# A change to a kernel

A Trainium2 kernel in raw Bass. Each change is traced through the code before it is run; then its result is given, and at the end why.

## The inputs

From the reference program:

~~~python
kernel_name = 'mk_cond_seq_d1_seqx_r4_6f64ac'
~~~

The reference program's inputs, by name, type and shape:

~~~text
x: float32 [64, 64, 256]
itok_B_0_2: int32 [64]
L0_cond_w1_nr: float32 [256, 256]
L0_cond_b1_nr: float32 [256]
L0_cond_w2_nr: float32 [256, 256]
L0_cond_b2_nr: float32 [256]
L0_cond_w1_tsr: float32 [256, 256]
L0_cond_b1_tsr: float32 [256]
L0_cond_w2_tsr: float32 [256, 256]
L0_cond_b2_tsr: float32 [256]
L0_cond_w1_sr: float32 [256, 512]
L0_cond_b1_sr: float32 [512]
L0_cond_w2_sr: float32 [512, 256]
L0_cond_b2_sr: float32 [256]
L0_cond_w3_sr: float32 [256, 256]
L0_cond_b3_sr: float32 [256]
L0_cond_gamma: float32 [256]
L0_cond_beta: float32 [256]
~~~

## The kernel

This version passes the check below. Parts that the changes do not touch are left out, as marked.

~~~python
from contextlib import ExitStack
import concourse.bass as bass
from concourse import mybir
ALU = mybir.AluOpType
ACT = mybir.ActivationFunctionType
AX = mybir.AxisListType
F32 = mybir.dt.float32
F32R = mybir.dt.float32r
I32 = mybir.dt.int32
U32 = mybir.dt.uint32
P = 128
EPS = 1e-5
NONE, SR, TSR, NR, HALF_TSR, HALF_NR, EMPTY = range(7)
ROUTES = 4
def build_cond_mlp(nc, x, cond, w1_nr, b1_nr, w2_nr, b2_nr, w1_tsr, b1_tsr, w2_tsr, b2_tsr,
                   w1_sr, b1_sr, w2_sr, b2_sr, w3_sr, b3_sr, gamma, beta, out):
    B, T, H = x.shape
    KT = H // P
    HT = w1_sr.shape[1] // P
    PER = 512 // T
    TT = PER * T // P
    ROWS = P // PER
    SLOTS = B // PER + ROUTES - 2
    GROUPS = SLOTS + 1
    MIN_GROUPS = B // PER
    NROWS = B * ROWS
    PLACES = SLOTS * PER
    POOL_TT = TT - 1
    HPER, HTT, HROWS = PER // 2, TT // 2, 2 * ROWS
    HNROWS = B * HROWS
    FAR = 1024.0
    assert KT == 2 and HT == 4 and TT * ROWS == T and TT == 4 and B % PER == 0
    with ExitStack() as ctx:
        def sb(name, shape, dt=F32):
            return ctx.enter_context(nc.sbuf_tensor(name, shape, dt))
        def sem(name):
            return ctx.enter_context(nc.semaphore(name))
# ... lines 38 to 42 left out
        w2_lo = sb("w2_lo", [P, HT, H], F32R)
        wf_raw = sb("wf_raw", [P, ROUTES - 1, KT, H])
        wf_hi = sb("wf_hi", [P, ROUTES * KT * H], F32R)
        wf_lo = sb("wf_lo", [P, ROUTES * KT * H], F32R)
        bias_rows = sb("bias_rows", [16, P])
        bias_cols = sb("bias_cols", [P, 16])
        bf_raw = sb("bf_raw", [2, ROUTES * H])
        bf_round = sb("bf_round", [2, ROUTES * H], F32R)
        bf_parts = sb("bf_parts", [P, ROUTES * H], F32R)
        bias_b = sb("bias_b", [P, ROUTES * H])
        minus_row = sb("minus_row", [2, 1])
        ones2 = sb("ones2", [P, P], F32R)
        gamma_b = sb("gamma_b", [P, H])
        beta_b = sb("beta_b", [P, H])
        ident = sb("ident", [P, P])
        ident_r = sb("ident_r", [P, P], F32R)
        half = sb("half", [P, TT])
        warm = sb("warm", [1, 1])
        warm_x = sb("warm_x", [P, 512], F32R)
        cond_col = sb("cond_col", [B, 1], I32)
        key = sb("key", [B, 1])
        route_id = sb("route_id", [B, ROUTES])
        own = sb("own", [B, ROUTES])
        before = sb("before", [B, ROUTES])
        tri = sb("tri", [B, B])
        ones_b = sb("ones_b", [B, B])
        steps_of = sb("steps_of", [B, ROUTES, PER])
        over = sb("over", [B, ROUTES, PER])
        over_before = sb("over_before", [B, ROUTES, PER])
        cnt = sb("cnt", [B, ROUTES])
        tsr_far = sb("tsr_far", [B, 1])
        past_tsr = sb("past_tsr", [B, PER])
        over_nr = sb("over_nr", [B, PER])
        nr_slack = sb("nr_slack", [B, 1])
        kinds = sb("kinds", [B, ROUTES + 2])
        own_kind = sb("own_kind", [B, ROUTES])
        own_full = sb("own_full", [B, 1])
        half_place = sb("half_place", [B, 1])
        half_row_place = sb("half_row_place", [B, P])
        half_row_val = sb("half_row_val", [B, P])
        half_row_at = sb("half_row_at", [B, P])
        half_load_idx = sb("half_load_idx", [P, 1], I32)
        near = sb("near", [B, 1])
        base = sb("base", [B, 1])
        rank_of = sb("rank_of", [B, ROUTES])
        rank = sb("rank", [B, 1])
        full = sb("full", [B, PER])
        passed = sb("passed", [B, 2, PER])
        nth = sb("nth", [B, 1])
        in_place = sb("in_place", [B, 1])
        slot_id = sb("slot_id", [B, GROUPS])
        in_slot = sb("in_slot", [B, SLOTS])
        row_place = sb("row_place", [B, P])
        row_val = sb("row_val", [B, P])
        row_at = sb("row_at", [B, P])
        load_idx = sb("load_idx", [P, SLOTS], I32)
        store_idx = sb("store_idx", [P, SLOTS], I32)
        place_id = sb("place_id", [B, PLACES])
        seq_ones = sb("seq_ones", [B, 2])
        place = sb("place", [B, 1])
        at_place = sb("at_place", [B, PLACES + HPER])
        place_tab = sb("place_tab", [1, 2, PLACES + HPER], I32)
        zeros = sb("zeros", [1, ROUTES + 2])
        ends = sb("ends", [1, ROUTES + 2])
        ended = sb("ended", [1, GROUPS, ROUTES + 2])
        cls_f = sb("cls_f", [1, GROUPS])
        cls_tab = sb("cls_tab", [1, GROUPS], I32)
        xs = [sb(f"xs{s}", [P, TT, H]) for s in range(SLOTS)]
        xs_half = sb("xs_half", [P, HTT, H])
        x_hi = [sb(f"x_hi{p}", [P, KT, 512], F32R) for p in range(2)]
        x_lo = [sb(f"x_lo{p}", [P, KT, 512], F32R) for p in range(2)]
        h_hi = sb("h_hi", [P, HT, 512], F32R)
        h_lo = sb("h_lo", [P, HT, 512], F32R)
        f_hi = [sb(f"f_hi{p}", [P, KT, 512], F32R) for p in range(2)]
        f_lo = [sb(f"f_lo{p}", [P, KT, 512], F32R) for p in range(2)]
        stats = sb("stats", [P, TT, 6])
        neg_mean = sb("neg_mean", [P, GROUPS, TT])
        var_eps = sb("var_eps", [P, GROUPS, TT])
        rstd = sb("rstd", [P, GROUPS, TT])
        shift = sb("shift", [P, SLOTS, TT])
        def psum(name, banks):
            return ctx.enter_context(nc.psum_tensor(name, [P, banks, 512], F32))
        ps_x = psum("ps_x", KT)
        ps_a = [psum(f"ps_a{m}", 1) for m in range(2)]
        ps_b = psum("ps_b", 1)
        ps_f = psum("ps_f", 2)
        ps_z = psum("ps_z", 1)
        cond_in = sem("cond_in")
        w_in = [sem(f"w_in{i}") for i in range(7)]
        rows_in = sem("rows_in")
        bf_in = sem("bf_in")
        bias_in = sem("bias_in")
        seeded = sem("seeded")
        bcast_in = sem("bcast_in")
        consts = sem("consts")
        pool_step = sem("pool_step")
        zeroed = sem("zeroed")
        dve_step = sem("dve_step")
        own_done = sem("own_done")
        counts_ps = sem("counts_ps")
        place_done = sem("place_done")
        rows_ps = sem("rows_ps")
        load_idx_done = sem("load_idx_done")
        store_idx_done = sem("store_idx_done")
        at_place_done = sem("at_place_done")
        places_ps = sem("places_ps")
        place_tab_done = sem("place_tab_done")
        tab_done = sem("tab_done")
        rows_t = sem("rows_t")
        bias_done = sem("bias_done")
        bf_rounded = sem("bf_rounded")
        bf_done = sem("bf_done")
        w_hi_done = sem("w_hi_done")
        wf_hi_done = sem("wf_hi_done")
        w_lo_done = sem("w_lo_done")
        wf_lo_done = sem("wf_lo_done")
        ident_done = sem("ident_done")
        x_loaded = [sem(f"x_loaded{s}") for s in range(SLOTS)]
        half_loaded = sem("half_loaded")
        half_place_done = sem("half_place_done")
        half_rows_ps = sem("half_rows_ps")
        half_idx_done = sem("half_idx_done")
        xT_ready = sem("xT_ready")
        x_hi_done = sem("x_hi_done")
        x_lo_done = sem("x_lo_done")
        mm_ready = sem("mm_ready")
        gelu_done = sem("gelu_done")
        low_done = sem("low_done")
        f_ready = sem("f_ready")
        y_done = sem("y_done")
        u_next = sem("u_next")
        u_last = sem("u_last")
        bn_done = sem("bn_done")
        agg_step = sem("agg_step")
        mv_done = sem("mv_done")
        rstd_step = sem("rstd_step")
        rstd_done = sem("rstd_done")
        z_done = sem("z_done")
        gam_pool, gam_dve = sem("gam_pool"), sem("gam_dve")
        o_pool, o_dve = sem("o_pool"), sem("o_dve")
        stored_next = sem("stored_next")
        stored_half = sem("stored_half")
        stored = [sem(f"stored{s}") for s in range(GROUPS)]
        ORDER_CONSTS, CONSTS = 10, 17
        WARM = 10
        EARLY = 3
        HID = 6
        SHORT, SHORT_STEP = (4, 6), (4, 2)
        def w_part(raw, src, hi, lo):
            return raw, src.rearrange("(k p) n -> p k n", p=P), hi, lo
        def w1_part(lo, hi, src):
            return w_part(w1_raw[:, :, lo:hi], src, w1_hi[:, :, lo:hi], w1_lo[:, :, lo:hi])
        def wf_part(n, route, src):
            cols = slice(route * KT * H, (route + 1) * KT * H)
            return w_part(wf_raw[:, n], src, wf_hi[:, cols].rearrange("p (k n) -> p k n", k=KT),
                          wf_lo[:, cols].rearrange("p (k n) -> p k n", k=KT))
        W_L1 = [w1_part(0, 512, w1_sr), w_part(w2_raw[:, :, :], w2_sr, w2_hi[:, :, :], w2_lo[:, :, :]),
                w1_part(512, 768, w1_tsr), w1_part(768, 1024, w1_nr)]
        W_F = [wf_part(0, SR, w3_sr), wf_part(1, TSR, w2_tsr), wf_part(2, NR, w2_nr)]
        L1_COL = {SR: 0, TSR: 512, NR: 768}
        L1_WAIT = {SR: 1, TSR: 3, NR: 4}
        def upto_x(g):
            return g + 2
        counts_pt = ps_a[0][0:B, 0, 0:ROUTES]
        ranks_pt = ps_a[0][0:B, 0, ROUTES:2 * ROUTES]
        rows_pt = ps_b[:, 0, 0:SLOTS]
        bias_pt = ps_a[1][:, 0, 0:16]
        places_pt = ps_z[0:1, 0, 0:2 * (PLACES + HPER)].rearrange("p (a n) -> p a n", a=2)
        half_rows_pt = ps_z[:, 0, 2 * (PLACES + HPER):2 * (PLACES + HPER) + 1]
        block = ctx.enter_context(nc.Block())
        def spread(row, tiles):
            return row[:, :].rearrange("p (a h) -> p a h", a=1).broadcast_to([P, tiles, H])
        def load_classes(eng, name):
            regs = [eng.alloc_register(f"{name}{s}") for s in range(GROUPS)]
            eng.load(regs, cls_tab[0:1, 0:GROUPS])
            return [eng.snap(r, min_val=0, max_val=EMPTY) for r in regs]
        def load_places(eng, regs, row, first, hi):
            eng.load(regs, place_tab[0:1, row, first:first + len(regs)])
            return [eng.snap(r, min_val=0, max_val=hi) for r in regs]
        def store_part(eng, seq_regs, taken_regs, g, first):
            eng.wait_ge(place_tab_done, 1)
            taken = load_places(eng, taken_regs, 1, g * PER + first, 1)
            seqs = load_places(eng, seq_regs, 0, g * PER + first, B - 1)
            eng.wait_ge(o_pool, g + 1)
            eng.wait_ge(o_dve, 2 * (g + 1))
            for j in range(PER // 2):
                rows = slice((first + j) * ROWS, (first + j + 1) * ROWS)
                eng.dma_start(out[bass.ds(seqs[j], 1), :, :].rearrange("a (q t) h -> (a q) t h", t=TT),
                              xs[g][rows, :, :], cond=(taken[j] > 0)).then_inc(stored_next, 16)
        def store_half_part(eng, seq_regs, taken_regs, g, first):
            eng.wait_ge(place_tab_done, 1)
            taken = load_places(eng, taken_regs[0:HPER // 2], 1, PLACES + first, 1)
            seqs = load_places(eng, seq_regs[0:HPER // 2], 0, PLACES + first, B - 1)
            eng.wait_ge(o_dve, 2 * (g + 1))
            for j in range(HPER // 2):
                rows = slice((first + j) * HROWS, (first + j + 1) * HROWS)
                eng.dma_start(out[bass.ds(seqs[j], 1), :, :].rearrange("a (q t) h -> (a q) t h", t=HTT),
                              xs_half[rows, :, :], cond=(taken[j] > 0)).then_inc(stored_half, 16)
        def each_step(eng, cls, step, half, finish):
            def end(s):
                with eng.If(cls[s] < EMPTY):
                    half(s)
                with eng.Else():
                    finish(s - 1)
            for s in range(SLOTS + 1):
                if s < MIN_GROUPS:
                    step(s)
                elif s < SLOTS:
                    with eng.If(cls[s] > NR):
                        if s == MIN_GROUPS:
                            end(s)
                        else:
                            with eng.If(cls[s - 1] < HALF_TSR):
                                end(s)
                            with eng.Else():
                                pass
                    with eng.Else():
                        step(s)
                else:
                    with eng.If(cls[s - 1] < HALF_TSR):
                        end(s)
                    with eng.Else():
                        pass
        def if_next(eng, cls, s, part, half_part):
            n = s + 1
            if n < MIN_GROUPS:
                part(n)
            elif n < SLOTS:
                with eng.If(cls[n] < HALF_TSR):
                    part(n)
                with eng.Else():
                    with eng.If(cls[n] < EMPTY):
                        half_part(n)
                    with eng.Else():
                        pass
            elif n == SLOTS:
                with eng.If(cls[n] < EMPTY):
                    half_part(n)
                with eng.Else():
                    pass
        @block.sync
        def _(sp):
            sp.dma_start(cond_col[:, :], cond.rearrange("(b a) -> b a", a=1)).then_inc(cond_in, 16)
            for i in (0, 1):
                sp.dma_start(W_L1[i][0], W_L1[i][1]).then_inc(w_in[i], 16)
            sp.dma_start(W_F[0][0], W_F[0][1]).then_inc(w_in[4], 16)
            sp.wait_ge(zeroed, 2)
            for r, b in ((SR, b3_sr), (TSR, b2_tsr), (NR, b2_nr)):
                sp.dma_start(bf_raw[:, r * H:(r + 1) * H], b.rearrange("(a n) -> a n", a=1).broadcast_to([2, H])
                             ).then_inc(bf_in, 16)
            for dst, b in ((gamma_b, gamma), (beta_b, beta)):
                sp.dma_start(dst[:, :], b.rearrange("(a n) -> a n", a=1).broadcast_to([P, H])
                             ).then_inc(bcast_in, 16)
            sp.wait_ge(x_loaded[0], 16)
            for i in (2, 3):
                sp.dma_start(W_L1[i][0], W_L1[i][1]).then_inc(w_in[i], 16)
            for i in (1, 2):
                sp.dma_start(W_F[i][0], W_F[i][1]).then_inc(w_in[4 + i], 16)
            for r, b in ((SR, b3_sr), (TSR, b2_tsr), (NR, b2_nr)):
                sp.dma_start(bias_b[:, r * H:(r + 1) * H], b.rearrange("(a n) -> a n", a=1).broadcast_to([P, H])
                             ).then_inc(bias_in, 16)
            sp.wait_ge(tab_done, 1)
            cls = load_classes(sp, "sp_cls")
            seq_regs = [sp.alloc_register(f"sp_seq{j}") for j in range(PER // 2)]
            taken_regs = [sp.alloc_register(f"sp_taken{j}") for j in range(PER // 2)]
            def sp_finish(g):
                store_part(sp, seq_regs, taken_regs, g - 1, 0)
                for s in range(g + 1):
                    if s != g - 1:
                        sp.wait_ge(stored[s], 16)
                sp.wait_ge(stored_next, 16 * PER)
            def sp_half(g):
                store_half_part(sp, seq_regs, taken_regs, g, 0)
                for s in range(g):
                    sp.wait_ge(stored[s], 16)
                sp.wait_ge(stored_half, 16 * HPER)
            each_step(sp, cls, lambda s: None, sp_half, sp_finish)
        @block.gpsimd
        def _(pool):
            nc.gpsimd.iota(route_id[:, :], [[-1, ROUTES]], base=NR, channel_multiplier=0,
                           allow_small_or_imprecise_dtypes=True).then_inc(consts, 1)
            nc.gpsimd.memset(ones_b[:, :], 1.0).then_inc(consts, 1)
            nc.gpsimd.memset(tri[:, :], 1.0).then_inc(pool_step, 1)
            nc.gpsimd.memset(bias_rows[:, :], 0.0).then_inc(zeroed, 1)
            pool.wait_ge(pool_step, 1)
            nc.gpsimd.affine_select(out=tri[:, :], in_=tri[:, :], compare_op=ALU.is_ge, fill=0.0,
                                    base=-1, pattern=[[1, B]], channel_multiplier=-1).then_inc(consts, 1)
            for first, n, base_at in ((0, TSR, 0), (TSR, 1, HPER), (NR, ROUTES - NR, 0)):
                nc.gpsimd.iota(steps_of[:, first:first + n, :], [[0, n], [PER, PER]], base=base_at,
                               channel_multiplier=0, allow_small_or_imprecise_dtypes=True).then_inc(consts, 1)
            nc.gpsimd.iota(full[:, :], [[PER, PER]], base=PER, channel_multiplier=0,
                           allow_small_or_imprecise_dtypes=True).then_inc(consts, 1)
            nc.gpsimd.iota(slot_id[:, :], [[1, GROUPS]], base=0, channel_multiplier=0,
                           allow_small_or_imprecise_dtypes=True).then_inc(consts, 1)
            nc.gpsimd.iota(row_place[:, :], [[1, PER], [0, ROWS]], base=0, channel_multiplier=0,
                           allow_small_or_imprecise_dtypes=True).then_inc(consts, 1)
            nc.gpsimd.iota(row_val[:, :], [[0, PER], [1, ROWS]], base=-NROWS, channel_multiplier=ROWS,
                           allow_small_or_imprecise_dtypes=True).then_inc(consts, 1)
            nc.gpsimd.iota(minus_row[:, :], [[0, 1]], base=0, channel_multiplier=-1,
                           allow_small_or_imprecise_dtypes=True).then_inc(consts, 1)
            nc.gpsimd.memset(ident[:, :], 0.0).then_inc(pool_step, 1)
            pool.wait_ge(pool_step, 2)
            nc.gpsimd.affine_select(out=ident[:, :], in_=ident[:, :], compare_op=ALU.not_equal, fill=1.0,
                                    base=0, pattern=[[-1, P]], channel_multiplier=1).then_inc(consts, 1)
            nc.gpsimd.memset(bf_raw[:, NONE * H:(NONE + 1) * H], 0.0).then_inc(zeroed, 1)
            nc.gpsimd.memset(bias_b[:, NONE * H:(NONE + 1) * H], 0.0).then_inc(zeroed, 1)
            nc.gpsimd.iota(place_id[:, :], [[1, PLACES]], base=0, channel_multiplier=0,
                           allow_small_or_imprecise_dtypes=True).then_inc(consts, 1)
            nc.gpsimd.iota(seq_ones[:, 0:1], [[0, 1]], base=0, channel_multiplier=1,
                           allow_small_or_imprecise_dtypes=True).then_inc(consts, 1)
            nc.gpsimd.memset(seq_ones[:, 1:2], 1.0).then_inc(consts, 1)
            nc.gpsimd.iota(half_row_place[:, :], [[1, HPER], [0, HROWS]], base=0, channel_multiplier=0,
                           allow_small_or_imprecise_dtypes=True).then_inc(consts, 1)
            nc.gpsimd.iota(half_row_val[:, :], [[0, HPER], [1, HROWS]], base=-HNROWS, channel_multiplier=HROWS,
                           allow_small_or_imprecise_dtypes=True).then_inc(consts, 1)
            nc.gpsimd.memset(half[:, :], -0.5).then_inc(pool_step, 1)
            x_rows = x.rearrange("b (q t) h -> (b q) (t h)", t=TT)
            out_rows = out.rearrange("b (q t) h -> (b q) (t h)", t=TT)
            half_x_rows = x.rearrange("b (q t) h -> (b q) (t h)", t=HTT)
            def gather(s):
                nc.gpsimd.indirect_dma_start(
                    out=xs[s][:, :, :].rearrange("p t h -> p (t h)"), out_offset=None, in_=x_rows,
                    in_offset=bass.IndirectOffsetOnAxis(ap=load_idx[:, s:s + 1], axis=0)
                ).then_inc(x_loaded[s], 16)
            pool.wait_ge(load_idx_done, 1)
            for s in range(EARLY):
                gather(s)
            none = slice(NONE * KT * H, (NONE + 1) * KT * H)
            for w in (wf_hi, wf_lo):
                nc.gpsimd.memset(w[:, none].bitcast(F32), 0.0).then_inc(wf_lo_done, 1)
            for i, (raw, _, hi, lo) in enumerate(W_F):
                pool.wait_ge(wf_hi_done, i + 1)
                nc.gpsimd.tensor_tensor(lo.rearrange("p k n -> p (k n)"), raw.rearrange("p k n -> p (k n)"),
                                        hi.bitcast(F32).rearrange("p k n -> p (k n)"), ALU.subtract
                                        ).then_inc(wf_lo_done, 1)
            for s in range(EARLY, SLOTS):
                gather(s)
            pool.wait_ge(half_idx_done, 1)
            nc.gpsimd.indirect_dma_start(
                out=xs_half[:, :, :].rearrange("p t h -> p (t h)"), out_offset=None, in_=half_x_rows,
                in_offset=bass.IndirectOffsetOnAxis(ap=half_load_idx[:, 0:1], axis=0)).then_inc(half_loaded, 16)
            pool.wait_ge(bcast_in, 16 * 2)
            pool.wait_ge(pool_step, 3)
            pool.wait_ge(tab_done, 1)
            cls = load_classes(pool, "pool_cls")
            last_row = pool.alloc_register("last_row")
            pool.reg_mov(last_row, NROWS - 1)
            def root(g, n=TT):
                pool.wait_ge(mv_done, g + 1)
                nc.gpsimd.tensor_tensor(rstd[:, g, 0:n], var_eps[:, g, 0:n], half[:, 0:n], ALU.pow
                                        ).then_inc(rstd_step, 1)
            def shifted(g):
                pool.wait_ge(rstd_step, g + 1)
                nc.gpsimd.tensor_tensor(shift[:, g, :], rstd[:, g, :], neg_mean[:, g, :], ALU.mult
                                        ).then_inc(rstd_done, 1)
            def times_gamma(g, n, z_count):
                tiles = xs[g][:, 0:n, :]
                pool.wait_ge(z_done, TT * g + z_count)
                nc.gpsimd.tensor_tensor(tiles, tiles, spread(gamma_b, n), ALU.mult).then_inc(gam_pool, 1)
            def plus_beta(g, n):
                tiles = xs[g][:, 0:n, :]
                pool.wait_ge(gam_pool, g + 1)
                nc.gpsimd.tensor_tensor(tiles, tiles, spread(beta_b, n), ALU.add).then_inc(o_pool, 1)
            def scatter(g, last):
                if g == 0:
                    pool.wait_ge(store_idx_done, 1)
                if not last:
                    pool.wait_ge(o_pool, g + 1)
                pool.wait_ge(o_dve, 2 * (g + 1))
                nc.gpsimd.indirect_dma_start(
                    out=out_rows, out_offset=bass.IndirectOffsetOnAxis(ap=store_idx[:, g:g + 1], axis=0),
                    in_=xs[g][:, :, :].rearrange("p t h -> p (t h)"), in_offset=None,
                    bounds_check=last_row, oob_is_err=False).then_inc(stored[g], 16)
            def pool_group(g):
                if g > 0:
                    times_gamma(g - 1, POOL_TT, TT)
                root(g)
                shifted(g)
                if g > 0:
                    plus_beta(g - 1, POOL_TT)
                    scatter(g - 1, False)
            def pool_step_of(s):
                if s > 0:
                    pool_group(s - 1)
            def pool_finish(g):
                root(g)
                times_gamma(g - 1, 2, 2)
                plus_beta(g - 1, 2)
                scatter(g, True)
            def pool_half(g):
                times_gamma(g - 2, 2, TT)
                plus_beta(g - 2, 2)
                root(g - 1)
                scatter(g - 2, False)
                root(g, HTT)
                scatter(g - 1, True)
            each_step(pool, cls, pool_step_of, pool_half, pool_finish)
        @block.scalar
        def _(act):
            act.wait_ge(zeroed, 1)
            for row, b in ((4 * SR, b1_sr), (4 * TSR, b1_tsr), (4 * NR, b1_nr), (14, b2_sr)):
                n = b.shape[0] // P
                act.dma_start(bias_rows[row:row + n, :], b.rearrange("(m p) -> m p", p=P)).then_inc(rows_in, 16)
            act.wait_ge(consts, CONSTS)
            nc.scalar.activation(warm[:, :], ident[0:1, 0:1], ACT.Gelu)
            nc.scalar.activation(ident_r[:, :], ident[:, :], ACT.Copy).then_inc(ident_done, 1)
            def w_high(i):
                act.wait_ge(w_in[i], 16)
                nc.scalar.activation(W_L1[i][2], W_L1[i][0], ACT.Copy).then_inc(w_hi_done, 1)
            def wf_high(i):
                act.wait_ge(w_in[4 + i], 16)
                nc.scalar.activation(W_F[i][2], W_F[i][0], ACT.Copy).then_inc(wf_hi_done, 1)
            def other_routes():
                for i in (2, 3):
                    w_high(i)
                for i in (1, 2):
                    wf_high(i)
            def x_high(g):
                act.wait_ge(xT_ready, upto_x(g))
                nc.scalar.activation(x_hi[g % 2][:, :, :], ps_x[:, :, :], ACT.Copy).then_inc(x_hi_done, 1)
            def x_high_half(g):
                act.wait_ge(xT_ready, upto_x(g))
                nc.scalar.activation(x_hi[g % 2][:, :, 0:HTT * P], ps_x[:, :, 0:HTT * P], ACT.Copy
                                     ).then_inc(x_hi_done, 1)
            def seed(g):
                if g == 0:
                    act.wait_ge(zeroed, 3)
                    act.wait_ge(bias_in, 16 * 3)
                else:
                    act.wait_ge(y_done, g)
                b_at = act.snap(cls[g].with_bounds(max_val=NR) * H)
                nc.scalar.activation(
                    ps_f[:, :, :].rearrange("p b (t h) -> p (b t) h", t=2),
                    bias_b[:, bass.ds(b_at, H)].rearrange("p (a h) -> p a h", a=1).broadcast_to([P, TT, H]),
                    ACT.Copy).then_inc(seeded, 1)
            def gelu(bank, hi, bias, nth, count):
                act.wait_ge(mm_ready, nth)
                nc.scalar.activation(hi, bank, ACT.Gelu, bias=bias)
                nc.scalar.activation(bank, bank, ACT.Gelu, bias=bias).then_inc(gelu_done, count)
            def z(g, t, dst):
                nc.scalar.activation(dst, xs[g][:, t, :], ACT.Identity, bias=shift[:, g, t:t + 1],
                                     scale=rstd[:, g, t:t + 1]).then_inc(z_done, 1)
            def normed(g):
                act.wait_ge(rstd_done, g + 1)
                if g > 0:
                    act.wait_ge(o_dve, 2 * g)
                z(g, TT - 1, ps_z[:, 0, 0:H])
                for t in range(TT - 1):
                    z(g, t, xs[g][:, t, :])
            def normed_shared(g):
                act.wait_ge(rstd_done, g + 1)
                act.wait_ge(o_dve, 2 * g)
                for t in (2, 3):
                    z(g, t, ps_z[:, 0, (t - 2) * H:(t - 1) * H])
                for t in (0, 1):
                    z(g, t, xs[g][:, t, :])
            def normed_second(g):
                act.wait_ge(rstd_done, g + 1)
                for t in range(TT):
                    z(g, t, xs[g][:, t, :] if t < 2 else ps_a[0][:, 0, (t - 2) * H:(t - 1) * H])
            seq_regs = [act.alloc_register(f"act_seq{j}") for j in range(PER // 2)]
            taken_regs = [act.alloc_register(f"act_taken{j}") for j in range(PER // 2)]
            w_high(0)
            w_high(1)
            wf_high(0)
            act.wait_ge(bf_in, 16 * 3)
            nc.scalar.activation(bf_round[:, :], bf_raw[:, :], ACT.Copy).then_inc(bf_rounded, 1)
            for kt in range(KT):
                act.wait_ge(xT_ready, kt + 1)
                nc.scalar.activation(x_hi[0][:, kt, :], ps_x[:, kt, :], ACT.Copy).then_inc(x_hi_done, 1)
            act.wait_ge(bias_done, 1)
            act.wait_ge(tab_done, 1)
            cls = load_classes(act, "act_cls")
            def act_step(s):
                f = f_hi[s % 2]
                if s > 0:
                    if_next(act, cls, s, x_high, x_high_half)
                    seed(s - 1)
                with act.If(cls[s] < TSR):
                    bias_at = act.snap(cls[s].with_bounds(max_val=SR) * 4)
                    banks = (ps_a[0], ps_a[1], ps_b, ps_a[0])
                    for m in range(HT):
                        gelu(banks[m][:, 0, :], h_hi[:, m, :], bias_cols[:, bass.ds(bias_at + m, 1)],
                             HID * s + m + 1, 1)
                        if s == 0 and m == 0:
                            x_high(1)
                    if s == 0:
                        other_routes()
                with act.Else():
                    if s == 0:
                        other_routes()
                    bias_at = act.snap(cls[s].with_bounds(max_val=NR) * 4)
                    for m in range(2):
                        gelu(ps_a[m][:, 0, :], f[:, m, :], bias_cols[:, bass.ds(bias_at + m, 1)],
                             HID * s + SHORT[m], SHORT_STEP[m])
                        if s == 0 and m == 0:
                            x_high(1)
                if s >= 2:
                    normed(s - 2)
                with act.If(cls[s] < TSR):
                    for m, bank in ((0, ps_a[1]), (1, ps_b)):
                        gelu(bank[:, 0, :], f[:, m, :], bias_cols[:, 14 + m:15 + m], HID * s + HT + m + 1, 1)
            def act_finish(g):
                normed_second(g - 1)
                store_part(act, seq_regs, taken_regs, g - 1, PER // 2)
            def act_half(g):
                f = f_hi[g % 2]
                bias_at = act.snap((cls[g].with_bounds(min_val=HALF_TSR, max_val=HALF_NR) - 2) * 4)
                for m in range(2):
                    gelu(ps_a[m][:, 0, 0:HTT * P], f[:, m, 0:HTT * P], bias_cols[:, bass.ds(bias_at + m, 1)],
                         HID * g + SHORT[m], SHORT_STEP[m])
                normed_shared(g - 2)
                store_half_part(act, seq_regs, taken_regs, g, HPER // 2)
            each_step(act, cls, act_step, act_half, act_finish)
        @block.vector
        def _(dve):
            step = [0]
            def chain(ins):
                step[0] += 1
                ins.then_inc(dve_step, 1)
                dve.wait_ge(dve_step, step[0])
# ... lines 564 to 602 left out
            chain(nc.vector.scalar_tensor_tensor(out=in_place[:, :], in0=nth[:, :], scalar=-float(PER),
                                                 in1=rank[:, :], op0=ALU.mult, op1=ALU.add))
            nc.vector.tensor_scalar(in_slot[:, :], slot_id[:, 0:SLOTS], base[:, 0:1], nth[:, 0:1],
                                    ALU.subtract, ALU.is_equal).then_inc(place_done, 1)
            nc.vector.scalar_tensor_tensor(out=row_at[:, :], in0=row_place[:, :], scalar=in_place[:, 0:1],
# ... lines 608 to 618 left out
            chain(nc.vector.tensor_scalar(kinds[:, HALF_TSR:HALF_TSR + 1], kinds[:, TSR:TSR + 1], float(PER),
                                          cnt[:, TSR:TSR + 1], ALU.mult, ALU.is_lt))
            chain(nc.vector.tensor_scalar(nr_slack[:, :], kinds[:, HALF_TSR:HALF_TSR + 1], -float(HPER), float(HPER),
                                          ALU.mult, ALU.add))
            chain(nc.vector.tensor_scalar(over_nr[:, :], steps_of[:, 0, :], nr_slack[:, 0:1], cnt[:, NR:NR + 1],
# ... lines 624 to 647 left out
            chain(nc.vector.scalar_tensor_tensor(out=half_place[:, :], in0=own_full[:, :], scalar=-float(PER),
                                                 in1=rank[:, :], op0=ALU.mult, op1=ALU.add))
            nc.vector.tensor_scalar(at_place[:, PLACES:PLACES + HPER], place_id[:, 0:HPER], half_place[:, 0:1], None,
                                    ALU.is_equal).then_inc(at_place_done, 1)
            nc.vector.scalar_tensor_tensor(out=half_row_at[:, :], in0=half_row_place[:, :], scalar=half_place[:, 0:1],
                                           in1=half_row_val[:, :], op0=ALU.is_equal, op1=ALU.mult
                                           ).then_inc(half_place_done, 1)
            def half_rows():
                dve.wait_ge(half_rows_ps, 1)
                nc.vector.tensor_scalar(half_load_idx[:, :], half_rows_pt, float(HNROWS), float(HNROWS - 1),
                                        ALU.add, ALU.min).then_inc(half_idx_done, 1)
            def w_low(i):
                dve.wait_ge(w_hi_done, i + 1)
                nc.vector.tensor_tensor(W_L1[i][3], W_L1[i][0], W_L1[i][2].bitcast(F32), ALU.subtract
                                        ).then_inc(w_lo_done, 1)
            def x_low(g):
                dve.wait_ge(x_hi_done, upto_x(g))
                nc.vector.tensor_tensor(x_lo[g % 2][:, :, :], ps_x[:, :, :], x_hi[g % 2][:, :, :].bitcast(F32),
                                        ALU.subtract).then_inc(x_lo_done, 1)
            def x_low_half(g):
                dve.wait_ge(x_hi_done, upto_x(g))
                nc.vector.tensor_tensor(x_lo[g % 2][:, :, 0:HTT * P], ps_x[:, :, 0:HTT * P],
                                        x_hi[g % 2][:, :, 0:HTT * P].bitcast(F32), ALU.subtract
                                        ).then_inc(x_lo_done, 1)
            def low(bank, hi, lo, nth, count):
                dve.wait_ge(gelu_done, nth)
                nc.vector.tensor_tensor(lo, bank, hi.bitcast(F32), ALU.subtract).then_inc(low_done, count)
            def moment_tiles(bank, n):
                return bank[:, 0, H:H + 2 * n].rearrange("p (t c) -> p t c", c=2)
            def whole_y(g):
                dve.wait_ge(f_ready, 2 * g + 2)
                nc.vector.tensor_tensor(xs[g][:, :, :], ps_f[:, :, :].rearrange("p b (t h) -> p (b t) h", t=2),
                                        xs[g][:, :, :], ALU.add).then_inc(y_done, 1)
                dve.wait_ge(y_done, g + 1)
                for t in range(TT):
                    nc.vector.bn_stats(stats[:, t, :], xs[g][:, t, :]).then_inc(bn_done, 1)
            def last_y(g):
                for b in range(2):
                    dve.wait_ge(f_ready, 2 * g + b + 1)
                    for t in range(2):
                        nc.vector.bn_stats(stats[:, 2 * b + t, :], ps_x[:, b, t * H:(t + 1) * H]
                                           ).then_inc(bn_done, 1)
            def moments(g, bank, n=TT):
                mv = moment_tiles(bank, n)
                dve.wait_ge(bn_done, TT * g + n)
                for t in range(n):
                    nc.vector.bn_aggr(mv[:, t, :], stats[:, t, :]).then_inc(agg_step, 1)
                dve.wait_ge(agg_step, TT * g + n)
                nc.vector.tensor_scalar(neg_mean[:, g, 0:n], mv[:, :, 0], -1.0, None, ALU.mult)
                nc.vector.tensor_scalar(var_eps[:, g, 0:n], mv[:, :, 1], EPS, None, ALU.add).then_inc(mv_done, 1)
            def gamma_beta(g, tiles, out_tiles, n, z_count):
                dve.wait_ge(z_done, TT * g + z_count)
                nc.vector.tensor_tensor(tiles, tiles, spread(gamma_b, n), ALU.mult).then_inc(gam_dve, 1)
                dve.wait_ge(gam_dve, g + 1)
                nc.vector.tensor_tensor(out_tiles, tiles, spread(beta_b, n), ALU.add).then_inc(o_dve, 2)
            def gamma_beta_one(g):
                gamma_beta(g, ps_z[:, :, 0:H], xs[g][:, TT - 1:TT, :], 1, 1)
            def gamma_beta_two(g):
                gamma_beta(g, ps_a[0][:, 0, :].rearrange("p (t h) -> p t h", t=2), xs[g][:, 2:TT, :], 2, TT)
            def gamma_beta_shared(g):
                gamma_beta(g, ps_z[:, 0, :].rearrange("p (t h) -> p t h", t=2), xs[g][:, 2:TT, :], 2, 2)
            def middle(g):
                whole_y(g)
                if g > 0:
                    dve.wait_ge(z_done, TT * (g - 1) + 1)
                moments(g, ps_z)
            def times_gamma_first(g, tile, n, done):
                for t in range(n):
                    nc.vector.scalar_tensor_tensor(out=tile(t), in0=tile(t), scalar=neg_mean[:, g, t:t + 1],
                                                   in1=gamma_b[:, :], op0=ALU.add, op1=ALU.mult).then_inc(done, 1)
            def root_and_beta(g, tile, out_tile, n, done):
                dve.wait_ge(rstd_step, g + 1)
                for t in range(n):
                    dve.wait_ge(done, t + 1)
                    ins = nc.vector.scalar_tensor_tensor(out=out_tile[:, t, :], in0=tile(t),
                                                         scalar=rstd[:, g, t:t + 1], in1=beta_b[:, :],
                                                         op0=ALU.mult, op1=ALU.add)
                ins.then_inc(o_dve, 2)
            def final(g):
                def tile(t):
                    return ps_x[:, t // 2, (t % 2) * H:(t % 2 + 1) * H]
                last_y(g)
                moments(g, ps_b)
                dve.wait_ge(mv_done, g + 1)
                times_gamma_first(g, tile, TT, u_last)
                gamma_beta_two(g - 1)
                root_and_beta(g, tile, xs[g], TT, u_last)
            def dve_half(g):
                f, f_l = f_hi[g % 2], f_lo[g % 2]
                def next_tile(t):
                    return ps_x[:, t // 2, (t % 2) * H:(t % 2 + 1) * H]
                def half_tile(t):
                    return ps_f[:, 0, t * H:(t + 1) * H]
                def next_stats(b):
                    dve.wait_ge(f_ready, 2 * (g - 1) + b + 1)
                    for t in (2 * b, 2 * b + 1):
                        nc.vector.bn_stats(stats[:, t, :], next_tile(t)).then_inc(bn_done, 1)
# ... lines 745 to 756 left out
                moments(g, ps_b, HTT)
                root_and_beta(g - 1, next_tile, xs[g - 1], TT, u_next)
                dve.wait_ge(mv_done, g + 1)
                times_gamma_first(g, half_tile, HTT, u_last)
                root_and_beta(g, half_tile, xs_half, HTT, u_last)
            w_low(0)
            dve.wait_ge(bf_rounded, 1)
# ... lines 764 to 774 left out
            def norm_part(s):
                if s == 1:
                    dve.wait_ge(places_ps, 1)
                    nc.vector.tensor_copy(place_tab[:, :, :], places_pt).then_inc(place_tab_done, 1)
                if s >= 1:
                    middle(s - 1)
                if s == 2:
                    dve.wait_ge(bcast_in, 16 * 2)
                if s >= 2:
                    gamma_beta_one(s - 2)
# ... lines 785 to 811 left out
        def _(pe):
# ... lines 813 to 821 left out
            def transpose_x(g):
                pe.wait_ge(x_loaded[g], 16)
                for kt in range(KT):
                    for t in range(TT):
                        mm = nc.tensor.transpose(ps_x[:, kt, t * P:(t + 1) * P],
                                                 xs[g][:, t, kt * P:(kt + 1) * P], ident[:, :])
                    if g == 0 or kt == KT - 1:
                        mm.then_inc(xT_ready, 1)
            def transpose_half(g):
                pe.wait_ge(half_loaded, 16)
                for kt in range(KT):
                    for t in range(HTT):
                        mm = nc.tensor.transpose(ps_x[:, kt, t * P:(t + 1) * P],
                                                 xs_half[:, t, kt * P:(kt + 1) * P], ident[:, :])
                mm.then_inc(xT_ready, 1)
            def next_x(g):
                pe.wait_ge(x_lo_done, upto_x(g))
                transpose_x(g + 1)
            def layer1(cols, g, bank, count, tokens=TT * P):
                xh, xl, dst = x_hi[g % 2][:, :, 0:tokens], x_lo[g % 2][:, :, 0:tokens], bank[:, 0, 0:tokens]
                for kt in range(KT):
                    if g == 0:
                        pe.wait_ge(x_hi_done, kt + 1)
                    nc.tensor.matmul(dst, w1_lo[:, kt, cols], xh[:, kt, :], start=(kt == 0), stop=False)
                    nc.tensor.matmul(dst, w1_hi[:, kt, cols], xh[:, kt, :], start=False, stop=False)
                for kt in range(KT):
                    if g == 0:
                        pe.wait_ge(x_lo_done, kt + 1)
                    mm = nc.tensor.matmul(dst, w1_hi[:, kt, cols], xl[:, kt, :], start=False, stop=(kt == KT - 1))
                mm.then_inc(mm_ready, count)
            def l1_cols(route, m):
                return slice(L1_COL[route] + m * P, L1_COL[route] + (m + 1) * P)
# ... lines 854 to 870 left out
            def short_first(route, g):
                pe.wait_ge(w_lo_done, L1_WAIT[route])
                for m in range(2):
                    if g > 0:
                        pe.wait_ge(low_done, HID * (g - 1) + SHORT[m])
                    layer1(l1_cols(route, m), g, ps_a[m], SHORT_STEP[m])
                    if g == 0 and m == 0:
                        next_x(0)
            def last_layer(g):
                if g == 0:
                    pe.wait_ge(wf_lo_done, 2 + len(W_F))
                    pe.wait_ge(bf_done, 1)
                pe.wait_ge(gelu_done, HID * g + HID)
                pe.wait_ge(seeded, g + 1)
                f_at = pe.snap(cls[g].with_bounds(max_val=NR) * (KT * H))
                for b in range(2):
                    last_products(g, ps_f, f_at, b, True)
            def bias_of(route):
                b_at = pe.snap(route * H)
                return bf_parts[:, bass.ds(b_at, H)].rearrange("p (a h) -> p a h", a=1).broadcast_to([P, 2, H])
            def last_products(g, ps, f_at, b, onto=False):
                fh, fl = f_hi[g % 2], f_lo[g % 2]
                parts = [(t, kt) for t in range(2) for kt in range(KT)]
                def product(stationary, weights, t, kt, last):
                    return nc.tensor.matmul(ps[:, b, t * H:(t + 1) * H],
                                            stationary[:, kt, (2 * b + t) * P:(2 * b + t + 1) * P],
                                            weights[:, bass.ds(f_at + kt * H, H)], start=False, stop=last,
                                            skip_group_check=onto)
                for t, kt in parts:
                    product(fh, wf_lo, t, kt, False)
                    product(fh, wf_hi, t, kt, False)
                pe.wait_ge(low_done, HID * g + HID)
                for t, kt in parts:
                    mm = product(fl, wf_hi, t, kt, (t, kt) == parts[-1])
                mm.then_inc(f_ready, 1)
            def bias_and_x(g, ps, bias, b):
                xh, xl = x_hi[g % 2], x_lo[g % 2]
                nc.tensor.matmul(ps[:, b, :].rearrange("p (t h) -> p t h", t=2), ones2[:, :], bias,
                                 start=True, stop=False)
                for t in range(2):
                    toks = slice((2 * b + t) * P, (2 * b + t + 1) * P)
                    for kt in range(KT):
                        dst = ps[:, b, t * H + kt * P:t * H + (kt + 1) * P]
                        nc.tensor.matmul(dst, xl[:, kt, toks], ident_r[:, :], start=False, stop=False)
                        nc.tensor.matmul(dst, xh[:, kt, toks], ident_r[:, :], start=False, stop=False)
            def last_layer_and_x(g, ps, route, banks):
                f_at = pe.snap(route * (KT * H))
                bias = bias_of(route)
                pe.wait_ge(ident_done, 1)
                for b in range(banks):
                    bias_and_x(g, ps, bias, b)
                pe.wait_ge(gelu_done, HID * g + HID)
                for b in range(banks):
                    last_products(g, ps, f_at, b)
            def next_to_last(g):
                route = cls[g].with_bounds(max_val=NR)
                f_at = pe.snap(route * (KT * H))
                bias = bias_of(route)
                pe.wait_ge(ident_done, 1)
                pe.wait_ge(gelu_done, HID * g + HID)
                for b in range(2):
                    bias_and_x(g, ps_x, bias, b)
                    last_products(g, ps_x, f_at, b)
            def last_group(g):
                last_layer_and_x(g, ps_x, cls[g].with_bounds(max_val=NR), 2)
            def half_first(route, g):
                pe.wait_ge(w_lo_done, L1_WAIT[route])
                for m in range(2):
                    pe.wait_ge(low_done, HID * (g - 1) + SHORT[m])
                    layer1(l1_cols(route, m), g, ps_a[m], SHORT_STEP[m], HTT * P)
            def half_group(g):
                route = cls[g].with_bounds(min_val=HALF_TSR, max_val=HALF_NR) - 2
                pe.wait_ge(x_lo_done, upto_x(g))
                with pe.If(cls[g] < HALF_NR):
                    half_first(TSR, g)
                with pe.Else():
                    half_first(NR, g)
                next_to_last(g - 1)
                pe.wait_ge(y_done, g - 1)
                last_layer_and_x(g, ps_f, route, 1)
            def long_second(g):
                pe.wait_ge(w_lo_done, 2)
                for m, bank in ((0, ps_a[1]), (1, ps_b)):
# ... lines 954 to 956 left out
                    for kt in range(HT):
                        if m == 0 and kt >= 2:
                            pe.wait_ge(low_done, HID * g + kt + 1)
                        nc.tensor.matmul(dst, w2_lo[:, kt, cols], h_hi[:, kt, :], start=(kt == 0), stop=False)
                        nc.tensor.matmul(dst, w2_hi[:, kt, cols], h_lo[:, kt, :], start=False, stop=False)
                        mm = nc.tensor.matmul(dst, w2_hi[:, kt, cols], h_hi[:, kt, :], start=False,
                                              stop=(kt == HT - 1))
                    mm.then_inc(mm_ready, 1)
# ... lines 965 to 993 left out
INPUTS = ["x", "itok_B_0_2"] + ["L0_cond_" + n for n in (
    "w1_nr", "b1_nr", "w2_nr", "b2_nr", "w1_tsr", "b1_tsr", "w2_tsr", "b2_tsr",
    "w1_sr", "b1_sr", "w2_sr", "b2_sr", "w3_sr", "b3_sr", "gamma", "beta")]
def kernel(**inputs):
    import numpy as np
    import concourse.bacc as bacc
    from concourse.bass_utils import run_bass_kernel_spmd
    nc = bacc.Bacc("TRN2", target_bir_lowering=False, num_devices=1)
    arrays, args = {}, []
    for name in INPUTS:
        a = np.ascontiguousarray(inputs[name])
        arrays[f"{name}_dram"] = a
        args.append(nc.dram_tensor(f"{name}_dram", a.shape, mybir.dt.from_np(a.dtype), kind="ExternalInput").ap())
    args.append(nc.dram_tensor("out_dram", inputs["x"].shape, F32, kind="ExternalOutput").ap())
# ... lines 1008 to 1011 left out
~~~

## The check

Each version is built for the chip and then run in the instruction-level simulator with its race detector on. The run must end, and the outputs must be finite and agree with the reference within bounds. A version can fail by a data race, a semaphore race, a deadlock, NaN or inf, wrong values, a read of memory that it has not written, or a refusal by the build. The simulator fills memory that was never written with NaN and refuses most reads of bytes that still belong to an earlier tile.

## Change 1, to the kernel above

~~~diff
--- before.py
+++ after.py
@@ -180,11 +180,10 @@
         z_done = sem("z_done")
         gam_pool, gam_dve = sem("gam_pool"), sem("gam_dve")
         o_pool, o_dve = sem("o_pool"), sem("o_dve")
-        stored_next = sem("stored_next")
-        stored_half = sem("stored_half")
-        stored = [sem(f"stored{s}") for s in range(GROUPS)]
+        stored = sem("stored")
         ORDER_CONSTS, CONSTS = 10, 17
         WARM = 10
+        STORES = SLOTS - 1 + PER
         EARLY = 3
         HID = 6
         SHORT, SHORT_STEP = (4, 6), (4, 2)
@@ -228,7 +227,7 @@
             for j in range(PER // 2):
                 rows = slice((first + j) * ROWS, (first + j + 1) * ROWS)
                 eng.dma_start(out[bass.ds(seqs[j], 1), :, :].rearrange("a (q t) h -> (a q) t h", t=TT),
-                              xs[g][rows, :, :], cond=(taken[j] > 0)).then_inc(stored_next, 16)
+                              xs[g][rows, :, :], cond=(taken[j] > 0)).then_inc(stored, 16)
         def store_half_part(eng, seq_regs, taken_regs, g, first):
             eng.wait_ge(place_tab_done, 1)
             taken = load_places(eng, taken_regs[0:HPER // 2], 1, PLACES + first, 1)
@@ -237,7 +236,7 @@
             for j in range(HPER // 2):
                 rows = slice((first + j) * HROWS, (first + j + 1) * HROWS)
                 eng.dma_start(out[bass.ds(seqs[j], 1), :, :].rearrange("a (q t) h -> (a q) t h", t=HTT),
-                              xs_half[rows, :, :], cond=(taken[j] > 0)).then_inc(stored_half, 16)
+                              xs_half[rows, :, :], cond=(taken[j] > 0)).then_inc(stored, 16)
         def each_step(eng, cls, step, half, finish):
             def end(s):
                 with eng.If(cls[s] < EMPTY):
@@ -307,16 +306,13 @@
             taken_regs = [sp.alloc_register(f"sp_taken{j}") for j in range(PER // 2)]
             def sp_finish(g):
                 store_part(sp, seq_regs, taken_regs, g - 1, 0)
-                for s in range(g + 1):
-                    if s != g - 1:
-                        sp.wait_ge(stored[s], 16)
-                sp.wait_ge(stored_next, 16 * PER)
+                if g + PER < STORES:
+                    sp.sem_inc(stored, 16 * (STORES - g - PER))
             def sp_half(g):
                 store_half_part(sp, seq_regs, taken_regs, g, 0)
-                for s in range(g):
-                    sp.wait_ge(stored[s], 16)
-                sp.wait_ge(stored_half, 16 * HPER)
+                sp.sem_inc(stored, 16 * (STORES - g - HPER))
             each_step(sp, cls, lambda s: None, sp_half, sp_finish)
+            sp.wait_ge(stored, 16 * STORES)
         @block.gpsimd
         def _(pool):
             nc.gpsimd.iota(route_id[:, :], [[-1, ROUTES]], base=NR, channel_multiplier=0,
@@ -412,7 +408,7 @@
                 nc.gpsimd.indirect_dma_start(
                     out=out_rows, out_offset=bass.IndirectOffsetOnAxis(ap=store_idx[:, g:g + 1], axis=0),
                     in_=xs[g][:, :, :].rearrange("p t h -> p (t h)"), in_offset=None,
-                    bounds_check=last_row, oob_is_err=False).then_inc(stored[g], 16)
+                    bounds_check=last_row, oob_is_err=False).then_inc(stored, 16)
             def pool_group(g):
                 if g > 0:
                     times_gamma(g - 1, POOL_TT, TT)
~~~

### Trace

1. The diff in order.
   - Declarations: `stored_next`, `stored_half` and the list `stored[...]` become one semaphore `stored`.
   - New constant `STORES = SLOTS - 1 + PER`.
   - `store_part`: the DMA increments `stored` instead of `stored_next`. It touches `xs[g]` rows and `out`.
   - `store_half_part`: the same, from `stored_half`. It touches `xs_half` and `out`.
   - `sp_finish`: waits removed, and a padding `sem_inc` of `16 * (STORES - g - PER)` added under a Python test.
   - `sp_half`: waits removed, and a padding `sem_inc` of `16 * (STORES - g - HPER)` added.
   - After `each_step` on sync: one `sp.wait_ge(stored, 16 * STORES)`.
   - `scatter`: increments `stored` instead of `stored[g]`.

2. Names. `STORES` is assigned after `SLOTS` and `PER`, and before the block functions that read it. `stored` is now a single object. Its printed uses are the two store helpers, `scatter`, `sp_finish`, `sp_half` and the final wait, and none indexes it. No printed line still names `stored_next` or `stored_half`. The left-out lines are mostly in vector and tensor code (`dve_half`, `dve_step_of`, `kernel`, `long_first`, `long_second`, `pe_step`). Nothing is assumed about them.

3. Does the finish path reach exactly `16 * STORES`? Let the last full group be g.
   - `pool_step_of(s)` calls `pool_group(s - 1)`, which scatters group s-2. Steps 0..g therefore scatter groups 0..g-2, that is g-1 DMAs.
   - `pool_finish(g)` adds `scatter(g, True)`, giving g scatters.
   - Group g-1 leaves through `store_part`: `PER // 2` DMAs on sync and `PER // 2` on scalar, PER in all.
   - DMA total is 16(g + PER), and padding 16(STORES - g - PER) brings it to 16·STORES.

   The sum is exact.

4. Numbers for the finish path, taking PER = 4 and B = 16 as an example: MIN_GROUPS = 4, SLOTS = 6, STORES = 9, target 144.
   - g = 3 (first possible end): 3 scatters + 4 stores = 112, padding 32, total 144.
   - g = 4: 128 + 16 = 144.
   - g = 5 = SLOTS-1: 144 with no padding. The test `if g + PER < STORES` is 9 < 9, false, so no zero increment is emitted.

   All three ends meet the wait.

5. The half path, with half group g.
   - Steps 0..g-1 scatter groups 0..g-3.
   - `pool_half(g)` scatters g-2 and g-1, so g scatters.
   - `store_half_part` issues `HPER // 2` DMAs on each of two queues, HPER in all.

   With the same numbers and HPER = 2:
   - g = 4: 6 DMAs = 96, padding 16·3 = 48, total 144.
   - g = 5: 112 + 32 = 144.
   - g = 6 = SLOTS: 128 + 16 = 144.

   In general the smallest padding is PER - 1 - HPER, which is 1 at PER = 4 and 3 at PER = 8. It is never negative.

6. Is an ending run exactly once? The final wait is now outside the branches, so an execution with no ending or with two would break the count.
   - At s = MIN_GROUPS the ending runs if `cls[s] > NR`.
   - For a later s it also needs `cls[s - 1] < HALF_TSR`, and at s = SLOTS only that.
   - Classes run full groups, then at most one half, then EMPTY. After an ending, `cls[s - 1]` is a half or EMPTY value and the later branches pass.
   - If all SLOTS groups are full, s = SLOTS ends it.

   Exactly one `sp_half` or `sp_finish` executes, and the old waits relied on the same selection. Scalar and gpsimd load the same `cls_tab`, so they choose the same path.

7. What of a conditional store with `taken[j]` zero? The earlier wait `sp.wait_ge(stored_next, 16 * PER)` needed PER full increments even though some places may be empty. That version passed with such waits, so a skipped DMA likely still delivers 16. The half helper had the same demand with `16 * HPER`. A shortage from skipped stores is therefore unlikely.

8. Can the wait be met early by a different set of increments? The Trainium skill's page "DMA: Bandwidth & Descriptors" warns that two in-flight DMAs sharing a semaphore can fill each other's count, so an intermediate threshold proves nothing. Here the sole wait on `stored` is for the sum of every increment on the executed path. With even one engine completion missing the value stays below 16·STORES. The padding is counted in that sum, so it cannot stand in for a landing DMA. The partial-count hazard has no wait to act on.

9. The padding against its neighbours. `sp.sem_inc` follows sync's own stores and precedes sync's wait in program order, and it is a sequencer operation. It may run before the scalar stores or the last scatter complete. Being additive, the order does not change the total, and no engine clears `stored` or waits on a smaller value.

10. Is mixing the sources legal? `stored` now takes increments from the gpsimd queue (SWDGE), from sync and scalar (HWDGE), and from sync itself. The same page asks for a dedicated semaphore that is zero at first DMA use. `stored` serves only output completion. Gpsimd's first `scatter(0)` normally comes well before the padding, yet scalar's DMAs can find a nonzero value. `stored_next` already let scalar's stores begin after sync's had counted up. Whether a builder check objects to software and hardware queues sharing one semaphore is not stated by the Trainium skill. Each DMA still adds 16 and the padding is a multiple of 16. This remains a modest risk.

11. Memory hazards from the removed waits. They all stood at the end of sync's stream, with no sync access after them, so none guarded a buffer reuse. The stores still wait on `place_tab_done` and `o_dve`, with `o_pool` as well for the full group. `scatter` keeps its waits. The written rows of `out` are unchanged. Completion of every output DMA is still awaited before the block ends, by the single total.

12. Weighing. The count is exact on each of the finish and half ends, one ending executes, and the wait admits no substitution. The riskiest new point is the shared `stored` incremented by three queues and by `sem_inc`. It is closed by `sp.wait_ge(stored, 16 * STORES)`, which demands every increment. The residual doubt is a builder or detector rule about mixed sources. The forecast is that the version passes.

Verdict before the run: it passes the check (chance of passing: 77 in 100).

### Result

The version failed with a semaphore race.

~~~text
SemaphoreRace: Activation (I-1525) increments semaphore 170:stored from 128 to 144 and is not ordered after Pool (I-5305)'s wait for it >= 128, which can be met by Pool (I-575) (incremented it to 16), Pool (I-586) (incremented it to 32), Pool (I-597) (incremented it to 48), Pool (I-608) (incremented it to 64), Pool (I-619) (incremented it to 80), Pool (I-630) (incremented it to 96), Pool (I-643) (incremented it to 112), Pool (I-647) (incremented it to 128) and also by Pool (I-586) (incremented it to 32), Pool (I-597) (incremented it to 48), Pool (I-608) (incremented it to 64), Pool (I-619) (incremented it to 80), Pool (I-630) (incremented it to 96), Pool (I-643) (incremented it to 112), Pool (I-647) (incremented it to 128) and this update: on hardware the wait may pass after either.
~~~

## Trying a fix

The message has Pool wait for `stored` >= 128. No printed Pool line waits on `stored`, so the build likely adds this completion wait for Pool's own DMAs. Here 128 is 8 * 16: `pool_half(8)` brings the scatters to eight. The Activation update is the store in `store_half_part`, moved to `stored` by the change. It is ordered neither after that wait nor after all eight scatters, so seven scatters and this store also make 128. Step 9's claim that no engine waits on a smaller value fails. Sync's store, `store_part` and both padding increments carry the same slip. Pool's scatters need a semaphore that nobody else increments. Sync can wait for exactly `16 * g` there, while the other stores share `stored_next`, with padding and one common wait.

~~~diff
--- before.py
+++ after.py
@@ -182,7 +182,7 @@
         o_pool, o_dve = sem("o_pool"), sem("o_dve")
         stored = sem("stored")
+        stored_next = sem("stored_next")
         ORDER_CONSTS, CONSTS = 10, 17
         WARM = 10
-        STORES = SLOTS - 1 + PER
         EARLY = 3
         HID = 6
@@ -228,5 +228,5 @@
                 rows = slice((first + j) * ROWS, (first + j + 1) * ROWS)
                 eng.dma_start(out[bass.ds(seqs[j], 1), :, :].rearrange("a (q t) h -> (a q) t h", t=TT),
-                              xs[g][rows, :, :], cond=(taken[j] > 0)).then_inc(stored, 16)
+                              xs[g][rows, :, :], cond=(taken[j] > 0)).then_inc(stored_next, 16)
         def store_half_part(eng, seq_regs, taken_regs, g, first):
             eng.wait_ge(place_tab_done, 1)
@@ -237,5 +237,5 @@
                 rows = slice((first + j) * HROWS, (first + j + 1) * HROWS)
                 eng.dma_start(out[bass.ds(seqs[j], 1), :, :].rearrange("a (q t) h -> (a q) t h", t=HTT),
-                              xs_half[rows, :, :], cond=(taken[j] > 0)).then_inc(stored, 16)
+                              xs_half[rows, :, :], cond=(taken[j] > 0)).then_inc(stored_next, 16)
         def each_step(eng, cls, step, half, finish):
             def end(s):
@@ -307,11 +307,11 @@
             def sp_finish(g):
                 store_part(sp, seq_regs, taken_regs, g - 1, 0)
-                if g + PER < STORES:
-                    sp.sem_inc(stored, 16 * (STORES - g - PER))
+                sp.wait_ge(stored, 16 * g)
             def sp_half(g):
                 store_half_part(sp, seq_regs, taken_regs, g, 0)
-                sp.sem_inc(stored, 16 * (STORES - g - HPER))
+                sp.sem_inc(stored_next, 16 * (PER - HPER))
+                sp.wait_ge(stored, 16 * g)
             each_step(sp, cls, lambda s: None, sp_half, sp_finish)
-            sp.wait_ge(stored, 16 * STORES)
+            sp.wait_ge(stored_next, 16 * PER)
         @block.gpsimd
         def _(pool):
~~~

After the patch only Pool scatters increment `stored`; each ending issues g of them, so sync's `16 * g` and Pool's 128 at g = 8 count every one. On `stored_next` the finish path adds PER stores, and the half path HPER stores plus PER - HPER of padding, so the wait for `16 * PER` needs all. The remaining risk is the unprinted Pool wait: were it to count fewer scatters on another path, or were a similar wait to exist for `stored_next`, another race would show. Chance of passing: 85 in 100.

The patched version passed the check.

The pass confirms that Pool's wait is safe once `stored` has only Pool's increments; who adds that wait stays a guess. The patch cures the fault but gives up the single semaphore and the scatters' share of the common wait. It was not run on a chip.

## Why change 1 failed

The rule that decides comes from the message: an increment that a wait does not count, but that can help to meet it, must be ordered after that wait, or after the increments that it does count. Otherwise it can help to meet the wait in place of one of them.

Before the change, each `stored[g]` was incremented by Pool's `scatter` alone, and `stored_next` and `stored_half` by sync and scalar alone. No store of another queue could therefore enter a count of Pool's scatters.

The Trainium skill, "DMA: Bandwidth & Descriptors", confirms that shared in-flight counts can fill early on trn2, so Pool's wait can pass early there. Harm is unsettled: sync's `sp.wait_ge(stored, 16 * STORES)` still demands every store, and what follows Pool's wait is not printed.

The trace in hindsight. Step 8 went wrong. It says "the sole wait on `stored` is for the sum of every increment", and step 9 repeats that no engine waits on a smaller value. Only the printed waits had been searched, yet that was taken as proof for the whole program.

Step 10 reached the right place, three queues on one semaphore, and cited the advice to dedicate one, but left it as a "modest risk". Its comparison with `stored_next` is true of a count that is not zero, but does not cover Pool's DMAs: only sync and scalar incremented that one. The separation in the passing kernel was the printed clue: in the printed lines, each semaphore that Pool's DMAs raised had Pool as its only source. The patched version restores that separation with two semaphores.

Step 12's closing line, `sp.wait_ge(stored, 16 * STORES)`, protects sync alone. The arithmetic of steps 3 to 5 recounts correctly, and the patched version's `sp.wait_ge(stored, 16 * g)` rests on the same g scatters. Step 11 holds for sync's printed waits but does not ask what Pool's completion wait would count.

To carry over, do not merge semaphores so that Pool-queue DMAs share one with DMAs of other queues: a wait for Pool's own share can be met with the help of any other increment, padding included, that is ordered neither after that wait nor after the increments that it counts.
